# Moving the h·q product of the last two chunks in each granule to a full-width multiply, with new semaphore counts and reordered ScalarE and VectorE schedules

A Trainium2 kernel in raw Bass, reviewed for correctness before it was run.

## The reference

~~~python
import numpy as np
import jax
import jax.numpy as jnp
def _softmax(x, axis=-1):
    return jax.nn.softmax(x, axis=axis)
def _gelu(x):
    return jax.nn.gelu(x, approximate=True)
def _silu(x):
    return jax.nn.silu(x)
def _sigmoid(x):
    return jax.nn.sigmoid(x)
def _layernorm(x, axis=-1, eps=1e-05):
    m = jnp.mean(x, axis=axis, keepdims=True)
    v = jnp.var(x, axis=axis, keepdims=True)
    return (x - m) / jnp.sqrt(v + eps)
def _scatter_add(tgt, idx, src, axis=0):
    return tgt.at[idx].add(src)
def _segment_sum(src, seg, n):
    return jax.ops.segment_sum(src, seg, n)
kernel_name = 'mk_rec_standalone_d1_rec_r8_e3acd2'
def setup_inputs(seed: int=0):
    np.random.seed(seed)
    _w = jnp.asarray
    def _rec_inputs():
        import jax
        import jax.numpy as jnp
        _rk = jax.random.key(seed)
        r_x0 = -0.000292821 + 1.00034 * jax.random.normal(jax.random.fold_in(_rk, 1), (512, 32, 64), jnp.float32)
        return r_x0
    r_x0 = _rec_inputs()
    def _L0_rec_setup():
        import jax, jax.numpy as jnp
        import numpy as np
        BATCH, FIELD, EMB = (256, 32, 64)
        LAYER_SIZES = [64, 64, 64]
        OUT_DIM = 1
        FINAL_DIM = sum(LAYER_SIZES)
        def _cin_layer(W, b, xk, x0):
            return jnp.einsum('ohm,bhd,bmd->bod', W, xk, x0) + b[None, :, None]
        key = jax.random.key(seed)
        ks = jax.random.split(key, 10)
        inp = {'x0': jax.random.normal(ks[0], (BATCH, FIELD, EMB), dtype=jnp.float32), 'W1': jax.random.normal(ks[1], (LAYER_SIZES[0], FIELD, FIELD), dtype=jnp.float32) * 0.05, 'b1': jax.random.normal(ks[2], (LAYER_SIZES[0],), dtype=jnp.float32) * 0.05, 'W2': jax.random.normal(ks[3], (LAYER_SIZES[1], LAYER_SIZES[0], FIELD), dtype=jnp.float32) * 0.05, 'b2': jax.random.normal(ks[4], (LAYER_SIZES[1],), dtype=jnp.float32) * 0.05, 'W3': jax.random.normal(ks[5], (LAYER_SIZES[2], LAYER_SIZES[1], FIELD), dtype=jnp.float32) * 0.05, 'b3': jax.random.normal(ks[6], (LAYER_SIZES[2],), dtype=jnp.float32) * 0.05, 'W_out': jax.random.normal(ks[7], (FINAL_DIM, OUT_DIM), dtype=jnp.float32) * 0.05, 'b_out': jax.random.normal(ks[8], (OUT_DIM,), dtype=jnp.float32) * 0.05}
        return inp
    _L0_rec_all = _L0_rec_setup()
    _L0_rec_in = {k: v for k, v in _L0_rec_all.items() if k in ('W1', 'b1', 'W2', 'b2', 'W3', 'b3', 'W_out', 'b_out')}
    del _L0_rec_all
    return {'r_x0': r_x0, 'L0_rec_W1': _L0_rec_in['W1'], 'L0_rec_b1': _L0_rec_in['b1'], 'L0_rec_W2': _L0_rec_in['W2'], 'L0_rec_b2': _L0_rec_in['b2'], 'L0_rec_W3': _L0_rec_in['W3'], 'L0_rec_b3': _L0_rec_in['b3'], 'L0_rec_W_out': _L0_rec_in['W_out'], 'L0_rec_b_out': _L0_rec_in['b_out']}
def reference(r_x0, L0_rec_W1, L0_rec_b1, L0_rec_W2, L0_rec_b2, L0_rec_W3, L0_rec_b3, L0_rec_W_out, L0_rec_b_out):
    import jax
    import jax.numpy as jnp
    def _L0_rec_ref(x0, W1, b1, W2, b2, W3, b3, W_out, b_out):
        import jax, jax.numpy as jnp
        import numpy as np
        BATCH, FIELD, EMB = (256, 32, 64)
        LAYER_SIZES = [64, 64, 64]
        OUT_DIM = 1
        FINAL_DIM = sum(LAYER_SIZES)
        def _cin_layer(W, b, xk, x0):
            return jnp.einsum('ohm,bhd,bmd->bod', W, xk, x0) + b[None, :, None]
        h1 = _cin_layer(W1, b1, x0, x0)
        h2 = _cin_layer(W2, b2, h1, x0)
        h3 = _cin_layer(W3, b3, h2, x0)
        stacked = jnp.concatenate([h1, h2, h3], axis=1)
        pooled = stacked.sum(axis=2)
        return pooled @ W_out + b_out
    y = _L0_rec_ref(r_x0, L0_rec_W1, L0_rec_b1, L0_rec_W2, L0_rec_b2, L0_rec_W3, L0_rec_b3, L0_rec_W_out, L0_rec_b_out)
    return y
_drawn_inputs = setup_inputs
def setup_inputs(seed=0):
    import zlib
    import numpy as np
    out = dict(_drawn_inputs(seed))
    spreads = {}
    factors = {'L0_rec_b2': 6.441}
    for name, (base, spread) in spreads.items():
        noise = np.random.default_rng([zlib.crc32(name.encode()), seed]).standard_normal(out[name].shape)
        drawn = base * np.exp(spread * noise) if base else spread * noise
        out[name] = jnp.asarray(drawn.astype(out[name].dtype))
    for name, factor in factors.items():
        out[name] = (out[name] * factor).astype(out[name].dtype)
    return out
~~~

## The kernel before

This version passed the check below.

~~~python
from contextlib import ExitStack
import numpy as np
import concourse.bass as bass
from concourse import mybir
F32 = mybir.dt.float32
F32R = mybir.dt.float32r
ALU = mybir.AluOpType
ACT = mybir.ActivationFunctionType
AX_X = mybir.AxisListType.X
P = 128
FIELDS = 32
UNITS = 64
QUADS = P // FIELDS
ROLLS = ((1, 2, 3, 4), (6, 9, 11, 14), (12, 13, 15, 16))
B, C, D = range(3)
AB, AC, DD, BC = range(4)
TILES = 4
PRODUCTS = (AB, AC, BC)
TURN = {t: n + 1 for n, t in enumerate(PRODUCTS)}
HI_TURN = {DD: 1, AB: 2, AC: 3, BC: 4}
BANK = 512
def constants():
    row, col = np.arange(P)[:, None], np.arange(P)[None, :]
    own = row % FIELDS == col % FIELDS
    rolled_c, rolled_d = (row % FIELDS == (col % FIELDS + np.array(ROLLS[i])[col // FIELDS]) % FIELDS for i in (C, D))
    is_x = row < 2 * FIELDS
    rolls = np.concatenate([is_x & rolled_c, is_x & (own | rolled_d)], 1)
    excess = -1.0 * (col >= 2 * FIELDS) * (own | rolled_d.T)
    turns = np.concatenate([np.eye(P), np.eye(P) / 2, excess], 1)
    g = np.arange(QUADS)[None, :]
    half = row // UNITS
    picks = [(g // 2 == s) & (g % 2 == half) for s in range(2)] + [row // FIELDS == g]
    return turns.astype(np.float32), rolls.astype(np.float32), np.concatenate(picks, 1).astype(np.float32)
def build(nc, x, W1, b1, W2, b2, W3, b3, W_out, b_out, turns_in, rolls_in, picks_in, y):
    BATCH, _, EMB = x.shape
    BJ = 16
    COLS = BJ * EMB
    HALVES = COLS // BANK
    GRANULES = BATCH // (QUADS * BJ)
    CHUNKS = GRANULES * QUADS
    MM = FIELDS * FIELDS
    HOM = UNITS * FIELDS
    PAIRS = QUADS // 2
    KINDS = 4
    with ExitStack() as ctx:
        def sb(name, shape, dt=F32):
            return ctx.enter_context(nc.sbuf_tensor(name, shape, dt))
        def sem(name):
            return ctx.enter_context(nc.semaphore(name))
        acc = ctx.enter_context(nc.psum_tensor("acc", [P, 4, BANK], F32))
        rolled = ctx.enter_context(nc.psum_tensor("rolled", [P, 2, HALVES, BANK], F32))
        x_all = sb("x_all", [P, GRANULES * COLS])
        x_rep = sb("x_rep", [P, QUADS, COLS])
        b_rep = sb("b_rep", [P, QUADS, COLS])
        parts = sb("parts", [P, KINDS, COLS])
        stack = sb("stack", [P, QUADS, COLS], F32R)
        z = sb("z", [P, TILES, COLS])
        z_hi = sb("z_hi", [P, 2, TILES, COLS], F32R)
        z_lo = sb("z_lo", [P, 2, TILES, COLS], F32R)
        late = sb("late", [P, 4, COLS])
        hq = late[:, 0:2, :]
        q_sb = late[:, 2:4, :]
        hq_sum = sb("hq_sum", [P, 2, GRANULES * BJ])
        x_sum = sb("x_sum", [P, GRANULES * BJ])
        turns = sb("turns", [P, 3, P])
        eye, eye_half, excess = (turns[:, i, :] for i in range(3))
        rolls = sb("rolls", [P, 2, P], F32R)
        picks = sb("picks", [P, 3, QUADS])
        cols = sb("cols", [P, 8])
        w3_col = sb("w3_col", [P, 1])
        v_w2 = sb("v_w2", [UNITS, FIELDS + 1])
        v_rep = sb("v_rep", [UNITS, QUADS, FIELDS])
        low = sb("low", [P, KINDS, FIELDS])
        w_hi = sb("w_hi", [P, TILES, P], F32R)
        w_lo = sb("w_lo", [P, TILES, P], F32R)
        w_dd = sb("w_dd", [P, P])
        low_hi = sb("low_hi", [P, P], F32R)
        low_lo = sb("low_lo", [P, P], F32R)
        beta = sb("beta", [P, 1])
        beta_pick = sb("beta_pick", [P, QUADS])
        b23 = sb("b23", [P, P])
        w23 = sb("w23", [P, QUADS])
        y_sb = sb("y_sb", [P, QUADS])
        DIAG = 2 * FIELDS + 1
        setup = x_all[:, 3 * COLS:]
        wg = setup[:, 0:FIELDS * DIAG]
        w2_sb = setup[0:UNITS, 2 * MM:4 * MM]
        w3_sb = setup[UNITS:P, 2 * MM:4 * MM]
        sym = setup[:, 4 * MM:4 * MM + TILES * P].rearrange("p (t k m) -> p t k m", k=QUADS, m=FIELDS)
        BC0, BC1 = ROLLS[C][0] - ROLLS[B][0], ROLLS[C][3] - ROLLS[B][3]
        sym_bc = setup[:, 4 * MM + TILES * P:4 * MM + TILES * P + (BC1 - BC0 + 1) * 2 * FIELDS].rearrange(
            "p (k m) -> p k m", m=2 * FIELDS)
        rolls_f = parts[:, 3, 0:2 * P]
        wgt = late[:].rearrange("p a b -> p (a b)")[:, 0:FIELDS * DIAG]
        def rows64(t):
            return t[:, 0:2 * MM].rearrange("p (m c) -> p m c", c=2 * FIELDS)
        def diagonals(t):
            return t.rearrange("p (m c) -> p c m", c=DIAG)
        w3_in, w2_in, w1_in, consts_in = sem("w3_in"), sem("w2_in"), sem("w1_in"), sem("consts_in")
        w3_col_in, w2_col_in, cols_late_in, rolls_read, low_zero = sem("w3_col_in"), sem("w2_col_in"), sem("cols_late_in"), sem("rolls_read"), sem("low_zero")
        v_done, v_copied, g_done, g_copied = sem("v_done"), sem("v_copied"), sem("g_done"), sem("g_copied")
        wg_doubled, wgt_done, sym_done, low_done = (
            sem("wg_doubled"), sem("wgt_done"), sem("sym_done"), sem("low_done"))
        table_in, half_done, final_lo_ready = sem("table_in"), sem("half_done"), sem("final_lo_ready")
        dd_turned, dd_copied, turned, low_turned = sem("dd_turned"), sem("dd_copied"), sem("turned"), sem("low_turned")
        hi_done, weights_ready, rolls_ready = sem("hi_done"), sem("weights_ready"), sem("rolls_ready")
        x_in = sem("x_in")
        x_hi_done, x_lo_done = sem("x_hi_done"), sem("x_lo_done")
        sq_done, sq_hi_done, sq_lo_done = sem("sq_done"), sem("sq_hi_done"), sem("sq_lo_done")
        stack_in = [sem(f"stack_in{g}") for g in range(QUADS)]
        first_in = [sem(f"first_in{p}") for p in range(PAIRS)]
        rep_in = [sem(f"rep_in{p}") for p in range(PAIRS)]
        b_in = [sem(f"b_in{p}") for p in range(PAIRS)]
        early_first_in, early_rep_in, early_b_in, early_b_rest_in, second_rep_in = (
            sem("early_first_in"), sem("early_rep_in"), sem("early_b_in"), sem("early_b_rest_in"), sem("second_rep_in"))
        def pairs_in(G, p):
            return G + 1 - (p == 0)
        c_rolled, d_rolled, squared, z_done = sem("c_rolled"), sem("d_rolled"), sem("squared"), sem("z_done")
        hi_ready, lo_ready, square_lo_ready, z_used = (
            sem("hi_ready"), sem("lo_ready"), sem("square_lo_ready"), sem("z_used"))
        stack_used, q_ready, hq_done, summed, x_summed = (
            sem("stack_used"), sem("q_ready"), sem("hq_done"), sem("summed"), sem("x_summed"))
        beta_ready, tail_ready, y_done, y_ready, y_out = (
            sem("beta_ready"), sem("tail_ready"), sem("y_done"), sem("y_ready"), sem("y_out"))
        def over_granules(engine, body):
            body(0, True, False)
            with engine.Fori(1, GRANULES - 1) as G:
                body(G, False, False)
            body(GRANULES - 1, False, True)
        G_BANKS, G_FIELDS = 4, FIELDS // 4
        g_psum = acc[UNITS:P, :, 0:G_FIELDS * (FIELDS + 1)].rearrange("p a (b c) -> p a b c", c=FIELDS + 1)
        def x_cols(G):
            return x_all[:, bass.ds(G * COLS, COLS)]
        block = ctx.enter_context(nc.Block())
        @block.sync
        def _(sp):
            x_dram = x.rearrange("(G j g) m d -> G (g m) j d", j=BJ, g=QUADS)
            def load_x(G):
                sp.dma_start(x_cols(G).rearrange("p (j d) -> p j d", d=EMB),
                             x_dram[bass.ds(G, 1)].rearrange("o p j d -> (o p) j d")).then_inc(x_in, 16)
            sp.dma_start(w3_sb, W3.rearrange("o h m -> o (h m)")).then_inc(w3_in, 16)
            load_x(0)
            sp.dma_start(rolls_f, rolls_in).then_inc(rolls_read, 16)
            def first_quadrant(G, p, first):
                if not first:
                    sp.wait_ge(z_done, len(PRODUCTS) * (QUADS * (G - 1) + 2 * p + 1) + TURN[AC])
                    sp.nop(nofuse=True)
                for g in (2 * p, 2 * p + 1):
                    sp.dma_start(x_rep[0:FIELDS, g, :],
                                 x_all[FIELDS * g:FIELDS * (g + 1), bass.ds(G * COLS, COLS)]).then_inc(first_in[p], 16)
            def other_quadrants(G, p):
                sp.wait_ge(first_in[p], 32 * pairs_in(G, p))
                sp.nop(nofuse=True)
                pair = slice(2 * p, 2 * p + 2)
                for k in range(1, QUADS):
                    sp.dma_start(x_rep[FIELDS * k:FIELDS * (k + 1), pair, :], x_rep[0:FIELDS, pair, :]).then_inc(rep_in[p], 16)
            def b_tiles(G, p, first):
                if not first:
                    sp.wait_ge(z_done, len(PRODUCTS) * (QUADS * (G - 1) + 2 * p + 2))
                    sp.nop(nofuse=True)
                sp.wait_ge(rep_in[p], 16 * (QUADS - 1) * pairs_in(G, p))
                sp.nop(nofuse=True)
                pair = slice(2 * p, 2 * p + 2)
                for k, roll in enumerate(ROLLS[B]):
                    sp.dma_start(b_rep[FIELDS * k:FIELDS * (k + 1), pair, :],
                                 x_rep[roll:roll + FIELDS, pair, :]).then_inc(b_in[p], 16)
            def stack_kinds(G, g, first, kinds=range(KINDS)):
                if not first:
                    sp.wait_ge(stack_used, QUADS * (G - 1) + g + 1)
                    sp.nop(nofuse=True)
                for k in kinds:
                    if g == 0:
                        sp.wait_ge((x_hi_done, x_lo_done, sq_hi_done, sq_lo_done)[k], G + 1)
                        sp.nop(nofuse=True)
                    sp.dma_start(stack[FIELDS * k:FIELDS * (k + 1), g, :].bitcast(F32),
                                 parts[FIELDS * g:FIELDS * (g + 1), k, :]).then_inc(stack_in[g], 16)
            def first_pair():
                sp.wait_ge(x_in, 16)
                for k in range(2):
                    sp.dma_start(x_rep[FIELDS * k:FIELDS * (k + 1), 0, :], x_all[0:FIELDS, 0:COLS]).then_inc(early_first_in, 16)
                stack_kinds(0, 0, True, range(3))
                sp.wait_ge(early_first_in, 32)
                for k in range(2):
                    roll = ROLLS[B][k]
                    sp.dma_start(b_rep[FIELDS * k:FIELDS * (k + 1), 0, :], x_rep[roll:roll + FIELDS, 0, :]).then_inc(early_b_in, 16)
                stack_kinds(0, 0, True, range(3, KINDS))
                sp.dma_start(rows64(wg)[0:UNITS, :, 0:FIELDS], W1).then_inc(w1_in, 16)
                sp.dma_start(turns[:].rearrange("p t c -> p (t c)"), turns_in).then_inc(consts_in, 16)
                stack_kinds(0, 1, True)
                load_x(1)
                sp.wait_ge(second_rep_in, 16 * QUADS)
                for k, roll in enumerate(ROLLS[B]):
                    sp.dma_start(b_rep[FIELDS * k:FIELDS * (k + 1), 1, :], x_rep[roll:roll + FIELDS, 1, :]).then_inc(b_in[0], 16)
            def granule(G, first, last):
                if first:
                    first_pair()
                else:
                    other_quadrants(G, 0)
                    b_tiles(G, 0, first)
                    stack_kinds(G, 0, first)
                if not first:
                    if not last:
                        load_x(G + 1)
                    stack_kinds(G, 1, first)
                first_quadrant(G, 1, first)
                stack_kinds(G, 2, first)
                other_quadrants(G, 1)
                stack_kinds(G, 3, first)
                b_tiles(G, 1, first)
                if not last:
                    sp.wait_ge(x_in, 16 * (G + 2))
                    sp.nop(nofuse=True)
                    first_quadrant(G + 1, 0, False)
            over_granules(sp, granule)
            sp.wait_ge(y_ready, 1)
            sp.dma_start(y.rearrange("(p g) o -> p (g o)", g=QUADS), y_sb[:]).then_inc(y_out, 16)
            sp.wait_ge(y_out, 16)
        @block.gpsimd
        def _(pool):
            pool.dma_start(picks[:].rearrange("p a b -> p (a b)"), picks_in).then_inc(cols_late_in, 16)
            pool.dma_start(cols[0:UNITS, 3:4], b2.rearrange("(p o) -> p o", o=1)).then_inc(cols_late_in, 16)
            pool.dma_start(cols[UNITS:P, 3:4], b3.rearrange("(p o) -> p o", o=1)).then_inc(cols_late_in, 16)
            pool.dma_start(cols[:, 4:5], W_out[UNITS:3 * UNITS, :]).then_inc(cols_late_in, 16)
            pool.dma_start(cols[:, 5:6], b_out.rearrange("(p o) -> p o", o=1).to_broadcast((P, 1))).then_inc(cols_late_in, 16)
            pool.dma_start(cols[0:UNITS, 0:1], b1.rearrange("(p o) -> p o", o=1)).then_inc(cols_late_in, 16)
            pool.dma_start(cols[UNITS:P, 0:1], W_out[0:UNITS, :]).then_inc(cols_late_in, 16)
            pool.wait_ge(x_in, 16)
            for k in range(2, QUADS):
                pool.dma_start(x_rep[FIELDS * k:FIELDS * (k + 1), 0, :], x_all[0:FIELDS, 0:COLS]).then_inc(early_rep_in, 16)
            pool.wait_ge(early_first_in, 32)
            for k in range(2, QUADS):
                roll = ROLLS[B][k]
                pool.dma_start(b_rep[FIELDS * k:FIELDS * (k + 1), 0, :], x_rep[roll:roll + FIELDS, 0, :]
                               ).then_inc(early_b_rest_in, 16)
            for k in range(QUADS):
                pool.dma_start(x_rep[FIELDS * k:FIELDS * (k + 1), 1, :], x_all[FIELDS:2 * FIELDS, 0:COLS]).then_inc(second_rep_in, 16)
            def lows(c, s, first, final):
                for t in (AB, BC) if final else PRODUCTS:
                    pool.wait_ge(hi_ready, TILES * c + HI_TURN[t])
                    if not first:
                        pool.wait_ge(z_used, TILES * (c - 2) + t + 1)
                    nc.gpsimd.tensor_tensor(z_lo[:, s, t, :], z[:, t, :], z_hi[:, s, t, :].bitcast(F32),
                                            ALU.subtract).then_inc(lo_ready, 1)
            def granule(G, first, last):
                for g in range(QUADS):
                    lows(QUADS * G + g, g % 2, first and g < 2, last and g == QUADS - 1)
            over_granules(pool, granule)
        @block.scalar
        def _(act):
            act.dma_start(w3_col[UNITS:P, :], W_out[2 * UNITS:3 * UNITS, :]).then_inc(w3_col_in, 16)
            act.dma_start(v_w2[:, FIELDS:FIELDS + 1], W_out[UNITS:2 * UNITS, :]).then_inc(w2_col_in, 16)
            act.dma_start(w2_sb, W2.rearrange("o h m -> o (h m)")).then_inc(w2_in, 16)
            def x_high(G, first):
                act.wait_ge(x_in, 16 * G + 16)
                if not first:
                    for g in range(QUADS):
                        act.wait_ge(stack_in[g], 16 * KINDS * G)
                act.nop(nofuse=True)
                nc.scalar.activation(parts[:, 0, :].bitcast(F32R), x_cols(G), ACT.Copy).then_inc(x_hi_done, 1)
            def square_high(G):
                nc.scalar.activation(parts[:, 2, :].bitcast(F32R), x_cols(G), ACT.Square).then_inc(sq_hi_done, 1)
            def square_full(G):
                nc.scalar.activation(parts[:, 3, :], x_cols(G), ACT.Square).then_inc(sq_done, 1)
            def highs(c, s, t, first):
                act.wait_ge(z_done, len(PRODUCTS) * c + TURN[t])
                if not first:
                    act.wait_ge(z_used, TILES * (c - 2) + t + 1)
                nc.scalar.activation(z_hi[:, s, t, :], z[:, t, :], ACT.Copy).then_inc(hi_ready, 1)
            def dd_rounded(c, s, first):
                act.wait_ge(d_rolled, c + 1)
                if not first:
                    act.wait_ge(z_used, TILES * (c - 2) + DD + 1)
                nc.scalar.activation(z_hi[:, s, DD, :], rolled[:, 1, :, :].rearrange("p a b -> p (a b)"),
                                     ACT.Square).then_inc(hi_ready, 1)
            def dd_full(c, first):
                if not first:
                    act.wait_ge(square_lo_ready, c)
                nc.scalar.activation(z[:, DD, :], rolled[:, 1, :, :].rearrange("p a b -> p (a b)"),
                                     ACT.Square).then_inc(squared, 1)
            def q_out(c, s, first):
                act.wait_ge(z_used, TILES * (c + 1))
                if not first:
                    act.wait_ge(hq_done, c - 1)
                nc.scalar.activation(q_sb[0:UNITS, s, :], acc[UNITS:P, 2 * s:2 * s + 2, :].rearrange("p a b -> p (a b)"),
                                     ACT.Identity, bias=cols[UNITS:P, 0:1]).then_inc(q_ready, 1)
            act.wait_ge(low_zero, 1)
            nc.scalar.activation(low[0:UNITS, 2:4, :], low[0:UNITS, 0:2, :], ACT.Square).then_inc(table_in, 1)
            x_high(0, True)
            act.wait_ge(rolls_ready, 1)
            square_high(0)
            square_full(0)
            def g_out(part):
                act.wait_ge(g_done, part + 1)
                nc.scalar.activation(
                    rows64(wg)[UNITS:P, 16 * part:16 * (part + 1), 0:FIELDS].rearrange("p (a b) c -> p a b c", a=2),
                    g_psum[:, 2 * part:2 * part + 2, :, 0:FIELDS], ACT.Copy).then_inc(g_copied, 1)
            g_out(0)
            dd_rounded(0, 0, True)
            highs(0, 0, AB, True)
            g_out(1)
            act.wait_ge(g_copied, 2)
            act.wait_ge(w1_in, 16)
            nc.scalar.activation(rows64(wgt)[:, :, FIELDS:FIELDS + FIELDS // 2],
                                 rows64(wg)[:, 0:FIELDS // 2, 0:FIELDS].rearrange("p r m -> p m r"),
                                 ACT.Copy).then_inc(wgt_done, 1)
            dd_full(0, True)
            highs(0, 0, AC, True)
            act.wait_ge(low_turned, 1)
            nc.scalar.activation(low_hi[:], acc[:, 3, 0:P], ACT.Copy).then_inc(hi_done, 1)
            act.wait_ge(turned, 1)
            nc.scalar.activation(w_hi[:].rearrange("p t c -> p (t c)"), acc[:, 2, :], ACT.Copy).then_inc(hi_done, 1)
            highs(0, 0, BC, True)
            act.wait_ge(cols_late_in, 7 * 16)
            def granule(G, first, last):
                for g in range(QUADS):
                    c = QUADS * G + g
                    if last and g == QUADS - 1:
                        continue
                    dd_rounded(c + 1, (g + 1) % 2, first and g == 0)
                    dd_full(c + 1, False)
                    highs(c + 1, (g + 1) % 2, AB, first and g == 0)
                    if g == 0 and not (first or last):
                        x_high(G + 1, False)
                    highs(c + 1, (g + 1) % 2, AC, first and g == 0)
                    if g == 0 and not (first or last):
                        square_high(G + 1)
                    if not first:
                        q_out(c, g % 2, False)
                    highs(c + 1, (g + 1) % 2, BC, first and g == 0)
                    if first and g == 0:
                        x_high(G + 1, False)
                        square_high(G + 1)
                    if first:
                        q_out(c, g % 2, g < 2)
                    if g == 0 and not last:
                        square_full(G + 1)
            over_granules(act, granule)
            for h in range(HALVES):
                act.wait_ge(half_done, h + 1)
                nc.scalar.activation(q_sb[0:UNITS, 1, h * BANK:(h + 1) * BANK], acc[UNITS:P, 2 + h, :],
                                     ACT.Identity, bias=cols[UNITS:P, 0:1]).then_inc(q_ready, 1)
        @block.vector
        def _(dve):
            def x_low(G):
                dve.wait_ge(x_hi_done, G + 1)
                nc.vector.tensor_tensor(parts[:, 1, :].bitcast(F32R), x_cols(G), parts[:, 0, :],
                                        ALU.subtract).then_inc(x_lo_done, 1)
            def sq_low(G):
                dve.wait_ge(sq_done, G + 1)
                nc.vector.tensor_tensor(parts[:, 3, :].bitcast(F32R), parts[:, 3, :], parts[:, 2, :],
                                        ALU.subtract).then_inc(sq_lo_done, 1)
            def sum_x(G):
                dve.wait_ge(x_in, 16 * G + 16)
                nc.vector.tensor_reduce(x_sum[:, bass.ds(G * BJ, BJ)], x_cols(G).rearrange("p (j d) -> p j d", d=EMB),
                                        AX_X, ALU.add).then_inc(x_summed, 1)
            def monomials(c, G, g, t, first, second=False):
                if t == AB and first:
                    dve.wait_ge(early_first_in, 32)
                    dve.wait_ge(early_rep_in, 32)
                    dve.wait_ge(early_b_in, 32)
                    dve.wait_ge(early_b_rest_in, 32)
                elif t == AB:
                    if second:
                        dve.wait_ge(second_rep_in, 16 * QUADS)
                    else:
                        dve.wait_ge(rep_in[g // 2], 16 * (QUADS - 1) * pairs_in(G, g // 2))
                    dve.wait_ge(b_in[g // 2], 16 * QUADS * (G + 1))
                if t == AC:
                    dve.wait_ge(c_rolled, c + 1)
                if not first:
                    dve.wait_ge(lo_ready, len(PRODUCTS) * (c - 1) + TURN[t])
                a, b = x_rep[:, g, :], b_rep[:, g, :]
                one, other = (a, b) if t == AB else (rolled[:, 0, :, :].rearrange("p a b -> p (a b)"), a if t == AC else b)
                nc.vector.tensor_tensor(z[:, t, :], one, other, ALU.mult).then_inc(z_done, 1)
            def square_low(c, s, first):
                dve.wait_ge(squared, c + 1)
                if not first:
                    dve.wait_ge(z_used, TILES * (c - 2) + DD + 1)
                nc.vector.tensor_tensor(z_lo[:, s, DD, :], z[:, DD, :], z_hi[:, s, DD, :].bitcast(F32),
                                        ALU.subtract).then_inc(square_lo_ready, 1)
            def final_low(c, s):
                dve.wait_ge(hi_ready, TILES * c + HI_TURN[AC])
                dve.wait_ge(z_used, TILES * (c - 2) + AC + 1)
                nc.vector.tensor_tensor(z_lo[:, s, AC, :], z[:, AC, :], z_hi[:, s, AC, :].bitcast(F32),
                                        ALU.subtract).then_inc(final_lo_ready, 1)
            def h_times_q(c, s, G, pair_slot, slot_taken):
                dve.wait_ge(q_ready, c + 1)
                if slot_taken:
                    dve.wait_ge(summed, 2 * G + pair_slot - 1)
                nc.vector.scalar_tensor_tensor(
                    out=hq[UNITS * s:UNITS * (s + 1), pair_slot, :],
                    in0=acc[0:UNITS, 2 * s:2 * s + 2, :].rearrange("p a b -> p (a b)"), scalar=cols[0:UNITS, 0:1],
                    in1=q_sb[0:UNITS, s, :], op0=ALU.add, op1=ALU.mult).then_inc(hq_done, 1)
            def sum_hq(G, pair_slot):
                dve.wait_ge(hq_done, QUADS * G + 2 * pair_slot + 2)
                nc.vector.tensor_reduce(hq_sum[:, pair_slot, bass.ds(G * BJ, BJ)],
                                        hq[:, pair_slot, :].rearrange("p (j d) -> p j d", d=EMB),
                                        AX_X, ALU.add).then_inc(summed, 1)
            nc.vector.memset(low[0:UNITS, 0:2, :], 0.0).then_inc(low_zero, 1)
            dve.wait_ge(rolls_read, 16)
            nc.vector.tensor_copy(rolls[:].rearrange("p t c -> p (t c)"), rolls_f).then_inc(rolls_ready, 1)
            x_low(0)
            sq_low(0)
            sum_x(0)
            dve.wait_ge(v_done, 1)
            nc.vector.tensor_copy(v_w2[:, 0:FIELDS], acc[0:UNITS, 0, 0:FIELDS]).then_inc(v_copied, 1)
            nc.vector.tensor_copy(v_rep[:], acc[0:UNITS, 0, 0:FIELDS].unsqueeze(1).to_broadcast((UNITS, QUADS, FIELDS))
                                  ).then_inc(v_copied, 1)
            monomials(0, 0, 0, AB, True)
            monomials(0, 0, 0, AC, True)
            dve.wait_ge(g_copied, 2)
            for k in range(2):
                nc.vector.tensor_copy(low[UNITS:P, k, :].rearrange("p (a b) -> p a b", a=G_BANKS),
                                      g_psum[:, :, :, FIELDS]).then_inc(low_done, 1)
            dve.wait_ge(w1_in, 16)
            nc.vector.tensor_copy(rows64(wg)[:, :, FIELDS:FIELDS + FIELDS // 2],
                                  rows64(wg)[:, :, 0:FIELDS // 2]).then_inc(wg_doubled, 1)
            nc.vector.tensor_copy(rows64(wgt)[:, :, 0:FIELDS],
                                  rows64(wg)[:, :, 0:FIELDS].rearrange("p r m -> p m r")).then_inc(wg_doubled, 1)
            dve.wait_ge(wg_doubled, 2)
            dve.wait_ge(wgt_done, 1)
            w_k, wt_k = diagonals(wg), diagonals(wgt)
            def both_orders(to, pick):
                nc.vector.tensor_tensor(to, pick(w_k), pick(wt_k), ALU.add).then_inc(sym_done, 1)
            both_orders(sym[:, DD, 0:2, :], lambda w: w[:, 12:14, :])
            both_orders(sym[:, DD, 2:3, :], lambda w: w[:, 15:16, :])
            nc.vector.tensor_copy(sym[:, DD, 3:4, :], w_k[:, 16:17, :]).then_inc(sym_done, 1)
            dve.wait_ge(table_in, 1)
            nc.vector.tensor_copy(low[:, 2:4, :], w_k[:, 0:1, :].to_broadcast((P, 2, FIELDS))).then_inc(low_done, 1)
            both_orders(sym[:, AB, :, :], lambda w: w[:, 1:5, :])
            both_orders(sym[:, AC, :, :].rearrange("p (a k) m -> p a k m", a=2),
                        lambda w: w[:, 6:16, :].rearrange("p (a k) m -> p a k m", a=2)[:, :, 0:4:3, :])
            for side in range(2):
                both_orders(sym_bc[:, :, FIELDS * side:FIELDS * (side + 1)], lambda w: w[:, BC0:BC1 + 1, :])
            dve.wait_ge(dd_turned, 1)
            nc.vector.tensor_copy(w_dd[:], acc[:, 1, 0:P]).then_inc(dd_copied, 1)
            dve.wait_ge(sym_done, 3 + 4)
            for j in range(QUADS):
                b = ROLLS[B][j]
                nc.vector.tensor_copy(sym[:, BC, j, :], sym_bc[:, ROLLS[C][j] - b - BC0, b:b + FIELDS]).then_inc(sym_done, 1)
            monomials(0, 0, 0, BC, True)
            dve.wait_ge(hi_done, 1)
            nc.vector.tensor_tensor(low_lo[:], acc[:, 3, 0:P], low_hi[:].bitcast(F32), ALU.subtract).then_inc(weights_ready, 1)
            dve.wait_ge(hi_done, 2)
            nc.vector.tensor_tensor(w_lo[:].rearrange("p t c -> p (t c)"), acc[:, 2, :],
                                    w_hi[:].bitcast(F32).rearrange("p t c -> p (t c)"), ALU.subtract).then_inc(weights_ready, 1)
            nc.vector.tensor_copy(beta[:], acc[:, 3, 2 * P:2 * P + 1]).then_inc(beta_ready, 1)
            square_low(0, 0, True)
            monomials(1, 0, 1, AB, False, second=True)
            dve.wait_ge(beta_ready, 1)
            dve.wait_ge(cols_late_in, 7 * 16)
            nc.vector.tensor_scalar(beta_pick[:], picks[:, 2, :], beta[:, 0:1], None, ALU.mult).then_inc(tail_ready, 1)
            nc.vector.tensor_copy(b23[:], cols[:, 3:4].to_broadcast((P, P))).then_inc(tail_ready, 1)
            nc.vector.tensor_scalar(w23[:], cols[:, 4:5].to_broadcast((P, QUADS)), float(EMB), None, ALU.mult).then_inc(tail_ready, 1)
            def granule(G, first, last):
                for g in range(QUADS):
                    c = QUADS * G + g
                    nG, ng = (G, g + 1) if g < QUADS - 1 else (G + 1, 0)
                    more = not (last and g == QUADS - 1)
                    if more and not (first and g == 0):
                        monomials(c + 1, nG, ng, AB, False)
                    if more:
                        monomials(c + 1, nG, ng, AC, False)
                    if not (first and g == 0):
                        h_times_q(c - 1, (g + 1) % 2, G if g else G - 1, ((g + 3) % 4) // 2, g % 2 == 1 and not first)
                    if more:
                        monomials(c + 1, nG, ng, BC, False)
                    if more:
                        if last and g == QUADS - 2:
                            final_low(c + 1, (g + 1) % 2)
                        square_low(c + 1, (g + 1) % 2, first and g == 0)
                    if g == (1 if first else 0) and not last:
                        x_low(G + 1)
                    if g == 1 and not last:
                        sq_low(G + 1)
                    if g == 0 and not first:
                        sum_hq(G - 1, 1)
                    if g == 3:
                        sum_hq(G, 0)
                    if g == (1 if last else 2) and not first:
                        sum_x(G)
            over_granules(dve, granule)
            for h in range(HALVES):
                cut = slice(h * BANK, (h + 1) * BANK)
                dve.wait_ge(q_ready, CHUNKS + h)
                if h == 0:
                    dve.wait_ge(summed, 2 * GRANULES - 1)
                nc.vector.scalar_tensor_tensor(
                    out=hq[UNITS:P, 1, cut], in0=acc[0:UNITS, 2 + h, :], scalar=cols[0:UNITS, 0:1],
                    in1=q_sb[0:UNITS, 1, cut], op0=ALU.add, op1=ALU.mult).then_inc(hq_done, 1)
                dve.wait_ge(hq_done, CHUNKS + h)
                at = (GRANULES - 1) * BJ + h * BJ // HALVES
                nc.vector.tensor_reduce(hq_sum[:, 1, at:at + BJ // HALVES], hq[:, 1, cut].rearrange("p (j d) -> p j d", d=EMB),
                                        AX_X, ALU.add).then_inc(summed, 1)
            dve.wait_ge(y_done, 1)
            nc.vector.tensor_scalar(y_sb[:], rolled[:, 1, 0, 0:QUADS], cols[:, 5:6], None, ALU.add).then_inc(y_ready, 1)
        @block.tensor
        def _(pe):
            pe.wait_ge(w3_in, 16)
            pe.wait_ge(w3_col_in, 16)
            w3_v = w3_sb.rearrange("p (h m) -> p m h", m=FIELDS)
            w2_v = w2_sb.rearrange("p (h m) -> p m h", m=FIELDS)
            for m in range(FIELDS):
                mm = nc.tensor.matmul(acc[0:UNITS, 0, m:m + 1], w3_v[:, m, :], w3_col[UNITS:P, :], start=True, stop=True)
            mm.then_inc(v_done, 1)
            def g_and_l(fields):
                for m in fields:
                    at = (m % G_FIELDS) * (FIELDS + 1)
                    mm = nc.tensor.matmul(acc[UNITS:P, m // G_FIELDS, at:at + FIELDS + 1], w2_v[:, m, :], v_w2[:],
                                          start=True, stop=True)
                return mm
            def roll(c, G, g, i, first):
                if i == D:
                    pe.wait_ge(stack_in[g], 16 * KINDS * (G + 1))
                if not first:
                    if i == C:
                        pe.wait_ge(z_done, len(PRODUCTS) * c)
                    else:
                        pe.wait_ge(squared, c)
                for h in range(HALVES):
                    mm = nc.tensor.matmul(rolled[:, i - C, h, :], rolls[:, i - C, :],
                                          stack[:, g, h * BANK:(h + 1) * BANK], start=True, stop=True)
                mm.then_inc(c_rolled if i == C else d_rolled, 1)
            pe.wait_ge(w2_in, 16)
            pe.wait_ge(w2_col_in, 16)
            pe.wait_ge(v_copied, 2)
            g_and_l(range(0, 16)).then_inc(g_done, 1)
            g_and_l(range(16, 24))
            pe.wait_ge(rolls_ready, 1)
            roll(0, 0, 0, D, True)
            g_and_l(range(24, 32)).then_inc(g_done, 1)
            roll(0, 0, 0, C, True)
            roll(1, 0, 1, D, False)
            pe.wait_ge(consts_in, 16)
            def turn(to, t):
                return nc.tensor.matmul(to, sym[:, t, :, :].rearrange("p k m -> p (k m)"), eye_half if t == DD else eye,
                                        start=True, stop=True)
            pe.wait_ge(sym_done, 3)
            turn(acc[:, 1, 0:P], DD).then_inc(dd_turned, 1)
            for t, ready in ((DD, 3), (AB, 4), (AC, 5)):
                pe.wait_ge(sym_done, ready)
                turn(acc[:, 2, t * P:(t + 1) * P], t)
            pe.wait_ge(low_zero, 1)
            pe.wait_ge(low_done, 3)
            pe.wait_ge(cols_late_in, 7 * 16)
            nc.tensor.matmul(acc[:, 3, 2 * P:2 * P + 1], v_rep[:].rearrange("p g m -> p (g m)"), cols[0:UNITS, 3:4],
                             start=True, stop=True)
            nc.tensor.matmul(acc[:, 3, 0:P], low[:].rearrange("p k m -> p (k m)"), eye, start=True, stop=False)
            pe.wait_ge(dd_copied, 1)
            nc.tensor.matmul(acc[:, 3, 0:P], excess, w_dd[:], start=False, stop=True).then_inc(low_turned, 1)
            pe.wait_ge(sym_done, 7 + QUADS)
            turn(acc[:, 2, BC * P:(BC + 1) * P], BC).then_inc(turned, 1)
            pe.wait_ge(weights_ready, 1)
            def lo_wait(c, t, final):
                if t == DD:
                    pe.wait_ge(square_lo_ready, c + 1)
                elif final and t == AC:
                    pe.wait_ge(final_lo_ready, 1)
                else:
                    pe.wait_ge(lo_ready, len(PRODUCTS) * c + TURN[t] - (final and t == BC))
            def granule(G, first, last):
                for g in range(QUADS):
                    c, s = QUADS * G + g, g % 2
                    nG, ng = (G, g + 1) if g < QUADS - 1 else (G + 1, 0)
                    def out(h):
                        return acc[:, 2 * s + h, :]
                    final = last and g == QUADS - 1
                    if not (final or first and g == 0):
                        roll(c + 1, nG, ng, D, False)
                    if not (first and g < 2):
                        pe.wait_ge(hq_done, c - 1)
                    for h in range(HALVES):
                        cut = stack[:, g, h * BANK:(h + 1) * BANK]
                        nc.tensor.matmul(out(h), low_hi[:], cut, start=True, stop=False)
                        mm = nc.tensor.matmul(out(h), low_lo[:], cut, start=False, stop=False)
                    mm.then_inc(stack_used, 1)
                    if first and g == 0:
                        pe.wait_ge(weights_ready, 2)
                        pe.wait_ge(beta_ready, 1)
                    def rounded(t, h):
                        cut = z_hi[:, s, t, h * BANK:(h + 1) * BANK]
                        nc.tensor.matmul(out(h), w_hi[:, t, :], cut, start=False, stop=False)
                        nc.tensor.matmul(out(h), w_lo[:, t, :], cut, start=False, stop=False)
                    def rest(t, h):
                        return nc.tensor.matmul(out(h), w_hi[:, t, :], z_lo[:, s, t, h * BANK:(h + 1) * BANK],
                                                start=False, stop=t == TILES - 1)
                    for t in range(TILES):
                        if t == AC and not final:
                            roll(c + 1, nG, ng, C, False)
                        pe.wait_ge(hi_ready, TILES * c + HI_TURN[t])
                        if final and t == TILES - 1:
                            for h in range(HALVES):
                                rounded(t, h)
                                if h == 0:
                                    lo_wait(c, t, final)
                                rest(t, h).then_inc(half_done, 1)
                            continue
                        for h in range(HALVES):
                            rounded(t, h)
                        lo_wait(c, t, final)
                        for h in range(HALVES):
                            mm = rest(t, h)
                        mm.then_inc(z_used, 1)
            over_granules(pe, granule)
            pe.wait_ge(tail_ready, 3)
            pe.wait_ge(x_summed, GRANULES)
            out = rolled[:, 1, 0, 0:QUADS]
            nc.tensor.matmul(out, b23[:], w23[:], start=True, stop=False)
            nc.tensor.matmul(out, x_sum[:], beta_pick[:], start=False, stop=False)
            pe.wait_ge(summed, 2 * GRANULES - 1)
            nc.tensor.matmul(out, hq_sum[:, 0, :], picks[:, 0, :], start=False, stop=False)
            pe.wait_ge(summed, 2 * GRANULES + 1)
            nc.tensor.matmul(out, hq_sum[:, 1, :], picks[:, 1, :], start=False, stop=True).then_inc(y_done, 1)
def kernel(r_x0, L0_rec_W1, L0_rec_b1, L0_rec_W2, L0_rec_b2, L0_rec_W3, L0_rec_b3, L0_rec_W_out, L0_rec_b_out):
    import concourse.bacc as bacc
    from concourse.bass_utils import run_bass_kernel_spmd
    names = ["x", "W1", "b1", "W2", "b2", "W3", "b3", "W_out", "b_out"]
    given = [r_x0, L0_rec_W1, L0_rec_b1, L0_rec_W2, L0_rec_b2, L0_rec_W3, L0_rec_b3, L0_rec_W_out, L0_rec_b_out]
    arrays = {n: np.ascontiguousarray(a) for n, a in zip(names, given)}
    arrays["turns_in"], arrays["rolls_in"], arrays["picks_in"] = constants()
    nc = bacc.Bacc("TRN2", target_bir_lowering=False, num_devices=1)
    args = [nc.dram_tensor(n, a.shape, mybir.dt.from_np(a.dtype), kind="ExternalInput").ap() for n, a in arrays.items()]
    y = nc.dram_tensor("y", (arrays["x"].shape[0], 1), F32, kind="ExternalOutput").ap()
    build(nc, *args, y)
    result = run_bass_kernel_spmd(nc, [arrays], core_ids=[0])
    return result.results[0]["y"]
~~~

## The change

The change takes work off VectorE. For chunks 2 and 3 of every granule except the last, ScalarE copies both q and h (with their biases) out of PSUM into the two 64-partition halves of `q_sb`. VectorE then forms both products with one 128-partition `pair_product` in the next granule, instead of two 64-partition operations reading PSUM. `q_count` and `hq_count` restate the `q_ready` and `hq_done` totals for the new pattern, and the per-chunk instruction order on ScalarE and VectorE is written out case by case to balance the engines.

~~~diff
--- before.py
+++ after.py
@@ -121,8 +121,13 @@
         stack_used, q_ready, hq_done, summed, x_summed = (
             sem("stack_used"), sem("q_ready"), sem("hq_done"), sem("summed"), sem("x_summed"))
         beta_ready, tail_ready, y_done, y_ready, y_out = (
             sem("beta_ready"), sem("tail_ready"), sem("y_done"), sem("y_ready"), sem("y_out"))
+        def q_count(G, g):
+            return 6 * G + (1, 2, 4, 6)[g]
+        def hq_count(G, g):
+            return 3 * G + (1, 2, 3, 3)[g]
+        Q_LAST, HQ_LAST = q_count(GRANULES - 1, 1), hq_count(GRANULES - 1, 1)
         def over_granules(engine, body):
             body(0, True, False)
             with engine.Fori(1, GRANULES - 1) as G:
                 body(G, False, False)
@@ -276,14 +281,25 @@
                 if not first:
                     act.wait_ge(square_lo_ready, c)
                 nc.scalar.activation(z[:, DD, :], rolled[:, 1, :, :].rearrange("p a b -> p (a b)"),
                                      ACT.Square).then_inc(squared, 1)
-            def q_out(c, s, first):
+            def q_out(c, G, g, first, paired):
                 act.wait_ge(z_used, TILES * (c + 1))
-                if not first:
-                    act.wait_ge(hq_done, c - 1)
-                nc.scalar.activation(q_sb[0:UNITS, s, :], acc[UNITS:P, 2 * s:2 * s + 2, :].rearrange("p a b -> p (a b)"),
+                if g == 0 and not first:
+                    act.wait_ge(hq_done, hq_count(G - 1, 3))
+                if g == 2:
+                    act.wait_ge(hq_done, hq_count(G, 0))
+                slot, half = (0, g % 2) if paired else (g % 2, 0)
+                nc.scalar.activation(q_sb[UNITS * half:UNITS * (half + 1), slot, :],
+                                     acc[UNITS:P, 2 * (g % 2):2 * (g % 2) + 2, :].rearrange("p a b -> p (a b)"),
                                      ACT.Identity, bias=cols[UNITS:P, 0:1]).then_inc(q_ready, 1)
+            def h_out(G, g):
+                if g == 2:
+                    act.wait_ge(hq_done, hq_count(G, 1))
+                    act.nop(nofuse=True)
+                nc.scalar.activation(q_sb[UNITS * (g % 2):UNITS * (g % 2 + 1), 1, :],
+                                     acc[0:UNITS, 2 * (g % 2):2 * (g % 2) + 2, :].rearrange("p a b -> p (a b)"),
+                                     ACT.Identity, bias=cols[0:UNITS, 0:1]).then_inc(q_ready, 1)
             act.wait_ge(low_zero, 1)
             nc.scalar.activation(low[0:UNITS, 2:4, :], low[0:UNITS, 0:2, :], ACT.Square).then_inc(table_in, 1)
             x_high(0, True)
             act.wait_ge(rolls_ready, 1)
@@ -315,26 +331,59 @@
                 for g in range(QUADS):
                     c = QUADS * G + g
                     if last and g == QUADS - 1:
                         continue
-                    dd_rounded(c + 1, (g + 1) % 2, first and g == 0)
-                    dd_full(c + 1, False)
-                    highs(c + 1, (g + 1) % 2, AB, first and g == 0)
-                    if g == 0 and not (first or last):
-                        x_high(G + 1, False)
-                    highs(c + 1, (g + 1) % 2, AC, first and g == 0)
-                    if g == 0 and not (first or last):
-                        square_high(G + 1)
-                    if not first:
-                        q_out(c, g % 2, False)
-                    highs(c + 1, (g + 1) % 2, BC, first and g == 0)
-                    if first and g == 0:
-                        x_high(G + 1, False)
-                        square_high(G + 1)
-                    if first:
-                        q_out(c, g % 2, g < 2)
-                    if g == 0 and not last:
-                        square_full(G + 1)
+                    if g == 0 and first:
+                        dd_rounded(c + 1, (g + 1) % 2, first and g == 0)
+                        dd_full(c + 1, False)
+                        highs(c + 1, (g + 1) % 2, AB, first and g == 0)
+                        highs(c + 1, (g + 1) % 2, AC, first and g == 0)
+                        highs(c + 1, (g + 1) % 2, BC, first and g == 0)
+                        if not last:
+                            x_high(G + 1, False)
+                        if not last:
+                            square_high(G + 1)
+                        q_out(c, G, g, first, g >= 2 and not last)
+                        if not last:
+                            square_full(G + 1)
+                    elif g == 0:
+                        dd_rounded(c + 1, (g + 1) % 2, first and g == 0)
+                        dd_full(c + 1, False)
+                        highs(c + 1, (g + 1) % 2, AB, first and g == 0)
+                        highs(c + 1, (g + 1) % 2, AC, first and g == 0)
+                        if not last:
+                            x_high(G + 1, False)
+                        if not last:
+                            square_high(G + 1)
+                        q_out(c, G, g, first, g >= 2 and not last)
+                        highs(c + 1, (g + 1) % 2, BC, first and g == 0)
+                    elif g == 1:
+                        dd_rounded(c + 1, (g + 1) % 2, first and g == 0)
+                        dd_full(c + 1, False)
+                        highs(c + 1, (g + 1) % 2, AB, first and g == 0)
+                        if not last:
+                            square_full(G + 1)
+                        highs(c + 1, (g + 1) % 2, AC, first and g == 0)
+                        q_out(c, G, g, first, g >= 2 and not last)
+                        highs(c + 1, (g + 1) % 2, BC, first and g == 0)
+                    elif g == 2:
+                        dd_rounded(c + 1, (g + 1) % 2, first and g == 0)
+                        dd_full(c + 1, False)
+                        highs(c + 1, (g + 1) % 2, AB, first and g == 0)
+                        highs(c + 1, (g + 1) % 2, AC, first and g == 0)
+                        q_out(c, G, g, first, g >= 2 and not last)
+                        highs(c + 1, (g + 1) % 2, BC, first and g == 0)
+                        if not last:
+                            h_out(G, g)
+                    elif g == 3:
+                        dd_rounded(c + 1, (g + 1) % 2, first and g == 0)
+                        dd_full(c + 1, False)
+                        highs(c + 1, (g + 1) % 2, AB, first and g == 0)
+                        highs(c + 1, (g + 1) % 2, AC, first and g == 0)
+                        q_out(c, G, g, first, g >= 2 and not last)
+                        highs(c + 1, (g + 1) % 2, BC, first and g == 0)
+                        if not last:
+                            h_out(G, g)
             over_granules(act, granule)
             for h in range(HALVES):
                 act.wait_ge(half_done, h + 1)
                 nc.scalar.activation(q_sb[0:UNITS, 1, h * BANK:(h + 1) * BANK], acc[UNITS:P, 2 + h, :],
@@ -382,18 +431,24 @@
                 dve.wait_ge(hi_ready, TILES * c + HI_TURN[AC])
                 dve.wait_ge(z_used, TILES * (c - 2) + AC + 1)
                 nc.vector.tensor_tensor(z_lo[:, s, AC, :], z[:, AC, :], z_hi[:, s, AC, :].bitcast(F32),
                                         ALU.subtract).then_inc(final_lo_ready, 1)
-            def h_times_q(c, s, G, pair_slot, slot_taken):
-                dve.wait_ge(q_ready, c + 1)
-                if slot_taken:
-                    dve.wait_ge(summed, 2 * G + pair_slot - 1)
+            def h_times_q(G, g, first):
+                dve.wait_ge(q_ready, q_count(G, g) if g < 2 else Q_LAST + 1)
+                if g == 0 and not first:
+                    dve.wait_ge(summed, 2 * G - 1)
+                if g == 2:
+                    dve.wait_ge(summed, 2 * G)
                 nc.vector.scalar_tensor_tensor(
-                    out=hq[UNITS * s:UNITS * (s + 1), pair_slot, :],
-                    in0=acc[0:UNITS, 2 * s:2 * s + 2, :].rearrange("p a b -> p (a b)"), scalar=cols[0:UNITS, 0:1],
-                    in1=q_sb[0:UNITS, s, :], op0=ALU.add, op1=ALU.mult).then_inc(hq_done, 1)
+                    out=hq[UNITS * (g % 2):UNITS * (g % 2 + 1), g // 2, :],
+                    in0=acc[0:UNITS, 2 * (g % 2):2 * (g % 2) + 2, :].rearrange("p a b -> p (a b)"), scalar=cols[0:UNITS, 0:1],
+                    in1=q_sb[0:UNITS, g % 2, :], op0=ALU.add, op1=ALU.mult).then_inc(hq_done, 1)
+            def pair_product(G_next):
+                dve.wait_ge(q_ready, q_count(G_next - 1, 3))
+                dve.wait_ge(summed, 2 * G_next - 1)
+                nc.vector.tensor_tensor(hq[:, 1, :], q_sb[:, 0, :], q_sb[:, 1, :], ALU.mult).then_inc(hq_done, 1)
             def sum_hq(G, pair_slot):
-                dve.wait_ge(hq_done, QUADS * G + 2 * pair_slot + 2)
+                dve.wait_ge(hq_done, hq_count(G, 2 * pair_slot + 1))
                 nc.vector.tensor_reduce(hq_sum[:, pair_slot, bass.ds(G * BJ, BJ)],
                                         hq[:, pair_slot, :].rearrange("p (j d) -> p j d", d=EMB),
                                         AX_X, ALU.add).then_inc(summed, 1)
             nc.vector.memset(low[0:UNITS, 0:2, :], 0.0).then_inc(low_zero, 1)
@@ -456,40 +511,64 @@
                 for g in range(QUADS):
                     c = QUADS * G + g
                     nG, ng = (G, g + 1) if g < QUADS - 1 else (G + 1, 0)
                     more = not (last and g == QUADS - 1)
-                    if more and not (first and g == 0):
+                    if g == 0:
+                        if not first:
+                            monomials(c + 1, nG, ng, AB, False)
+                        monomials(c + 1, nG, ng, AC, False)
+                        if not first:
+                            pair_product(G)
+                        monomials(c + 1, nG, ng, BC, False)
+                        square_low(c + 1, (g + 1) % 2, first and g == 0)
+                        if not (first or last):
+                            x_low(G + 1)
+                    elif g == 1:
                         monomials(c + 1, nG, ng, AB, False)
-                    if more:
                         monomials(c + 1, nG, ng, AC, False)
-                    if not (first and g == 0):
-                        h_times_q(c - 1, (g + 1) % 2, G if g else G - 1, ((g + 3) % 4) // 2, g % 2 == 1 and not first)
-                    if more:
+                        h_times_q(G, 0, first)
                         monomials(c + 1, nG, ng, BC, False)
-                    if more:
-                        if last and g == QUADS - 2:
+                        square_low(c + 1, (g + 1) % 2, first and g == 0)
+                        if first:
+                            x_low(G + 1)
+                        if not last:
+                            sq_low(G + 1)
+                        if last:
+                            sum_x(G)
+                    elif g == 2:
+                        monomials(c + 1, nG, ng, AB, False)
+                        monomials(c + 1, nG, ng, AC, False)
+                        h_times_q(G, 1, first)
+                        monomials(c + 1, nG, ng, BC, False)
+                        if last:
                             final_low(c + 1, (g + 1) % 2)
                         square_low(c + 1, (g + 1) % 2, first and g == 0)
-                    if g == (1 if first else 0) and not last:
-                        x_low(G + 1)
-                    if g == 1 and not last:
-                        sq_low(G + 1)
-                    if g == 0 and not first:
-                        sum_hq(G - 1, 1)
-                    if g == 3:
+                        if not first:
+                            sum_hq(G - 1, 1)
+                    elif g == 3:
+                        if more:
+                            monomials(c + 1, nG, ng, AB, False)
+                        if more:
+                            monomials(c + 1, nG, ng, AC, False)
+                        if last:
+                            h_times_q(G, 2, first)
+                        if more:
+                            monomials(c + 1, nG, ng, BC, False)
+                        if more:
+                            square_low(c + 1, (g + 1) % 2, False)
                         sum_hq(G, 0)
-                    if g == (1 if last else 2) and not first:
-                        sum_x(G)
+                        if not (first or last):
+                            sum_x(G)
             over_granules(dve, granule)
             for h in range(HALVES):
                 cut = slice(h * BANK, (h + 1) * BANK)
-                dve.wait_ge(q_ready, CHUNKS + h)
+                dve.wait_ge(q_ready, Q_LAST + 2 + h)
                 if h == 0:
                     dve.wait_ge(summed, 2 * GRANULES - 1)
                 nc.vector.scalar_tensor_tensor(
                     out=hq[UNITS:P, 1, cut], in0=acc[0:UNITS, 2 + h, :], scalar=cols[0:UNITS, 0:1],
                     in1=q_sb[0:UNITS, 1, cut], op0=ALU.add, op1=ALU.mult).then_inc(hq_done, 1)
-                dve.wait_ge(hq_done, CHUNKS + h)
+                dve.wait_ge(hq_done, HQ_LAST + 2 + h)
                 at = (GRANULES - 1) * BJ + h * BJ // HALVES
                 nc.vector.tensor_reduce(hq_sum[:, 1, at:at + BJ // HALVES], hq[:, 1, cut].rearrange("p (j d) -> p j d", d=EMB),
                                         AX_X, ALU.add).then_inc(summed, 1)
             dve.wait_ge(y_done, 1)
@@ -567,9 +646,12 @@
                     final = last and g == QUADS - 1
                     if not (final or first and g == 0):
                         roll(c + 1, nG, ng, D, False)
                     if not (first and g < 2):
-                        pe.wait_ge(hq_done, c - 1)
+                        if g < 2:
+                            pe.wait_ge(q_ready, q_count(G - 1, g + 2))
+                        else:
+                            pe.wait_ge(hq_done, hq_count(G, g - 2))
                     for h in range(HALVES):
                         cut = stack[:, g, h * BANK:(h + 1) * BANK]
                         nc.tensor.matmul(out(h), low_hi[:], cut, start=True, stop=False)
                         mm = nc.tensor.matmul(out(h), low_lo[:], cut, start=False, stop=False)
~~~

## The check

The check is the build for the chip, then a run in the instruction-level simulator with its race detector on. The run must end, and the outputs must be finite and agree with the reference within bounds. The ways it can end:

A. it passes
B. a data race: two accesses to the same memory (SBUF, PSUM or DRAM) that nothing orders, a PSUM bank conflict among them
C. a semaphore race: a wait that different increments can meet, or an increment or clear that is not ordered with a wait and can change what the wait sees
D. deadlock or hang: instructions wait on each other for ever, whether the build finds the cycle, the simulator stops, or the run times out
E. NaN or inf turns up in an output or on the way
F. wrong values: finite, but they differ from the reference by more than the check allows
G. a read of memory that was never written or still holds another tile's data, or an access out of bounds
H. the build refuses the kernel: no space, an operand or instruction that the hardware rules do not allow, or a check of the builder such as low-precision accumulation
I. the chip stops the program with an error

## The review, before the run

Sizes: BATCH 512 gives GRANULES = 8, CHUNKS = 32, COLS = 1024. `over_granules` runs body 0 (first), a loop over 1..6, and body 7 (last).

**Counts of the new scheme.**
- `q_ready` rises by 6 per granule: `q_out` for g = 0, 1, then `q_out` and `h_out` for g = 2, then both for g = 3. This matches `(1, 2, 4, 6)`. The last granule reaches 43, 44, 45, and the two final halves reach 46 and 47. `Q_LAST` = 44, so the waits at 45 and 46 + h fit.
- `hq_done` rises by 3 per granule. The last granule gives 22, 23, 24, then 25 and 26, and `HQ_LAST + 2 + h` fits.
- `summed` stands at 2G−1 on entering granule G, 2G after g = 2 and 2G+1 after g = 3. It ends at 17, as PE expects.

**Buffers of the new scheme.**
- `q_sb`, g = 0 and 1: ScalarE waits for `hq_count(G - 1, 3)`, so the previous `pair_product` has read both slots.
- `q_sb`, g = 2: `q_out` waits for `h_times_q(G,0)` and `h_out` for `h_times_q(G,1)`. The upper halves for g = 3 are covered by the g = 0 wait.
- `q_sb`, final write to slot 1: ordered through PE's `hq_count(7,1)` wait and `half_done`.
- `hq`: slot 0 is guarded by `summed` ≥ 2G−1. Slot 1 is guarded by 2G−1 in `pair_product` and 2G in the last granule.
- `acc`: for g < 2 PE waits for the `h_out` of the same banks. For g ≥ 2 it waits for `h_times_q`, which itself waited for `q_out`. Banks 0–1 and 2–3 never meet across engines.
- Setup alias of `late` with `wgt`: every write to `q_sb` follows `z_used`, hence the weights. Safe.
- - Deadlock: `q_out` before BC waits for PE's chunk c, whose inputs come from earlier steps, and at g = 0 and g = 2 also for the `hq_done` counts above. `pair_product` waits only for the previous granule. No cycle found.
- Operand partitions, the `b1` bias (`cols_late_in` is awaited on ScalarE) and the arithmetic are sound.

**Reordered side work.** `x_high`, `square_high`, `x_low`, `sq_low` and `sum_x` each run once per granule. `square_full` does not.

In the ScalarE body, the `if g == 0 and first:` branch ends with `if not last: square_full(G + 1)`. The `elif g == 1:` branch also has `if not last: square_full(G + 1)`, with no test for `first`. Granule 0 therefore issues `square_full(1)` twice. The old code had one call, `if g == 0 and not last`.

`sq_done` becomes 1 at setup, then 2 and 3 in granule 0, then 4 in granule 1 for `square_full(2)`. VectorE's `sq_low(G)` still does `dve.wait_ge(sq_done, G + 1)`.

- `sq_low(1)` waits for 2, met by the first call. The second call rewrites `parts[:, 3, :]` while `sq_low(1)` reads and rewrites it in place.
- `sq_low(2)` waits for 3, met in granule 0, so it no longer waits for `square_full(2)`. The same lag holds through granule 6.

No other path supplies the order. Before `sq_low(G+1)`, VectorE waits on `lo_ready` of chunk c, on `q_ready` from ScalarE's g = 0 step, and on `squared` ≥ c+2. The `dd_full(c+1)` that satisfies the last wait is issued before `highs(..., AB)` and `square_full`. In the other direction, ScalarE's waits reach VectorE only as far as the AB monomial, issued before `sq_low`.

The timing margin is also thin. After `dd_full`, ScalarE needs about 1 µs for AB and 1 µs for the square. In a middle granule VectorE has only `square_low`, about 1.2 µs, before `sq_low`. An overlap would put a stale or unreduced square into `stack`. A detector working from semaphore order should report the unordered pair on `parts[:, 3, :]` before any output is compared.

Least trusted place: the `square_full(G + 1)` in ScalarE's g == 1 branch.

A 6%, B 82%, C 3%, D 3%, E 0.5%, F 4%, G 0.5%, H 1%, I 0%

Forecast: B

## The result

The version failed with a data race.

~~~text
RaceCondition: Single-core race (core 0)
WRITE(parts) without proper synchronization with prior op WRITE(parts) which is Activation instruction #26, but this WRITE is only synchronized with Activation instructions through #20.
Prior Instruction I-568 : ACT Activation out=[dt.float32@parts_set+3072:[[4096, 128], [1, 1024]]] in=[dt.float32@x_all_set+1024:[[8192, 128], [1, 1024]], 0, 1, 0] func=ActivationFunctionType.Square  update:S[sq_done]++1
Current Instruction I-577 : ACT Activation out=[dt.float32@parts_set+3072:[[4096, 128], [1, 1024]]] in=[dt.float32@x_all_set+1024:[[8192, 128], [1, 1024]], 0, 1, 0] func=ActivationFunctionType.Square  update:S[sq_done]++1
~~~

## The repair

A later version passed the same check. Against the failing version:

~~~diff
--- before.py
+++ after.py
@@ -360,7 +360,7 @@
                         dd_rounded(c + 1, (g + 1) % 2, first and g == 0)
                         dd_full(c + 1, False)
                         highs(c + 1, (g + 1) % 2, AB, first and g == 0)
-                        if not last:
+                        if not (first or last):
                             square_full(G + 1)
                         highs(c + 1, (g + 1) % 2, AC, first and g == 0)
                         q_out(c, G, g, first, g >= 2 and not last)
~~~

## Why

`square_full(G + 1)` is issued twice in granule 0.

On ScalarE, the branch `if g == 0 and first:` ends with `if not last:` / `square_full(G + 1)`. The branch `elif g == 1:` holds the same two lines with no test for `first`. In granule 0, `last` is false, so both calls run with G + 1 = 1.

The tool's operands identify this pair. `parts` has rows of 4 × 1024 elements, so `parts_set+3072` is `parts[:, 3, :]`. `x_all_set+1024` is column 1 × COLS, the data of granule 1. Both instructions are `ACT.Square` over that input with `update:S[sq_done]++1`. Both are therefore `square_full(1)`: I-568 from g = 0, I-577 from g = 1.

Here the detector wanted a synchronised order even between two writes by one engine. With one call per granule the order exists. `x_high(G + 1)` comes before `square_full(G + 1)` and waits `act.wait_ge(stack_in[g], 16 * KINDS * G)`, with G the granule passed in. Those DMAs read `parts` kind 3 after `sq_lo_done`, which follows `sq_low`, which waited for `sq_done` of the earlier square. No `x_high` stands between the two calls of granule 0.

The numbers fit a count. ScalarE issues three DMAs, then 14 activations in setup, then in granule 0 at g = 0 nine more, the last being `square_full(1)`. Counted from 1, that call is #26. #20 is then `highs` of AB for chunk 1. At the second call the furthest chain back to ScalarE is this: `highs` of AB for chunk 2 waits on `z_done`; that monomial waited for `lo_ready` ≥ 4; and GpSimd's AB subtraction for chunk 1 had waited for the `hi_ready` raised by #20. The tool's numbering scheme is not shown, so this count is a fit and not a proof.

The duplicate has two further effects in the code. First, `sq_low(1)` waits for `sq_done` ≥ 2, which the first call already meets. The second square then rewrites `parts[:, 3, :]` with nothing ordering it against the in-place subtraction. Second, `sq_done` runs one ahead from then on, so `sq_low(2)` waits for 3, a value reached in granule 0, and no longer waits for `square_full(2)`. The run stopped before either was reported.

The repair is one line: the condition in the g = 1 branch becomes `if not (first or last):`. Granule 0 now issues `square_full` only at g = 0. Granules 1 to 6 issue it only at g = 1. `sq_done` gets 1 in setup, 1 in granule 0 and 6 in the loop, 8 in all, matching `dve.wait_ge(sq_done, G + 1)` for G = 0 to 7. An `x_high` again lies between successive `square_full` calls. This cures the fault: it removes the surplus write and its surplus increment.

The new q and h path (`q_count`, `hq_count`, `h_out`, `pair_product` and PE's new waits) is untouched by the repair and passed with it, so it has no part in this failure.

The evidence does not settle whether the simulator would also have reported the `sq_low` pairs, nor what values the failing version would have produced.

## On a chip

The reported pair alone would probably do no harm, since the code writes the same squares twice from one engine and the PSUM page calls ScalarE's queue strict FIFO. The same duplicate could do harm on a chip: the second square, or in later granules a square `sq_low` no longer waits for, can land around VectorE's in-place subtraction and send an unreduced or stale square into `stack`. This rests on the code and on the Trainium skill's architecture page, which calls unsynchronised access by independent engines a real hazard; no chip run is shown.

## The review in hindsight

The review was right in cause and letter. The deciding step was counting how often each piece of reordered side work runs per granule, with `first` and `last` put in for each branch: "Granule 0 therefore issues `square_full(1)` twice." The running value of `sq_done` against `G + 1` then showed which waits had lost their meaning.

One real gap concerns the pair itself. The review searched for an order only between ScalarE's square and VectorE's `sq_low`, and expected that pair to be reported. The detector stopped on the two squares themselves, both on ScalarE. Asking what orders one `square_full` with the next would have led to the `stack_in` waits in `x_high`, and to the fact that no `x_high` lies between the two calls. The discussion of microseconds was not needed either, since the message speaks of synchronisation between instructions and not of time.

## What to carry to other kernels

When a schedule with compact conditions is unrolled into one branch per case, count how often each call runs for the first, middle and last trip, and set that total against the old code and against every wait on its semaphore. A surplus call both writes a buffer again and pushes its semaphore ahead, so later waits can pass early. Check two writes by the same engine to one buffer as well: in this run the detector did not accept one engine's issue order between them, and a duplicate can fall outside the semaphore chain that protected the single call.
